# A change to a kernel

A Trainium2 kernel in raw Bass. Each change is traced through the code before it is run; then its result is given, and at the end why.

## The kernel

This version passes the check below.

~~~python
import concourse.bass as bass
from concourse import mybir
from contextlib import ExitStack
F32 = mybir.dt.float32
BF16 = mybir.dt.bfloat16
ALU = mybir.AluOpType
ACT = mybir.ActivationFunctionType
def lstm_then_gru_residual(nc, x, cond, Wx, Wh, b, W_z, U_z, C_z, b_z, W_r, U_r, C_r, b_r, W, U, C, b_h, out):
    N, T, D = x.shape
    P = 128
    assert D == P and Wx.shape[1] == 4 * P and T % 4 == 0 and 4 * N == P
    NG = 4
    L = NG * N
    R = 3 * N
    TG = P // N
    Q = T // TG
    NP = T // 2
    LAG = 3
    x_groups = x.rearrange("b (q t) d -> q t b d", t=TG)
    out_groups = out.rearrange("b (q t) d -> q t b d", t=TG)
    ctx = ExitStack()
    with ctx:
        def sb(name, shape, dt=F32):
            return ctx.enter_context(nc.sbuf_tensor(name, shape, dt))
        def bank(name):
            return ctx.enter_context(nc.psum_tensor(name, [P, 512], F32))
        def sem(name):
            return ctx.enter_context(nc.semaphore(name))
        ident = sb("ident", [P, P])
        ident16 = sb("ident16", [P, P], BF16)
        x_rows = sb("x_rows", [P, Q, D])
        cond_rows = sb("cond_rows", [N, D])
        X2 = sb("X2", [P, T * N])
        condT = sb("condT", [P, N])
        Wx_raw = sb("Wx_raw", [P, NG * P])
        Wh_raw = sb("Wh_raw", [P, NG * P])
        Wx_s = sb("Wx_s", [P, NG * P])
        Wh_s = sb("Wh_s", [P, NG * P])
        gW_raw = sb("gW_raw", [P, 3, P])
        gU_raw = sb("gU_raw", [P, 3, P])
        gC = sb("gC", [P, 3, P])
        gW = sb("gW", [P, 3, P])
        gU = sb("gU", [P, 3, P])
        gb = sb("gb", [P, 3])
        V = sb("V", [P, 3, N])
        V_left = sb("V_left", [P, 2, R])
        V_part = sb("V_part", [P, 3, R], BF16)
        b_rows = sb("b_rows", [96, P])
        b_left = sb("b_left", [96, 2, P])
        b_part = sb("b_part", [96, 3, P], BF16)
        b_stat = sb("b_stat", [96, P], BF16)
        pick32 = sb("pick32", [96, NG])
        pick = sb("pick", [96, 2, NG, N], BF16)
        gates = sb("gates", [P, 2, 5 * N])
        vu = sb("vu", [P, 2, 2 * N])
        th = sb("th", [P, 2, N])
        H = sb("H", [P, 4 * N])
        X1 = sb("X1", [P, 4 * N])
        G = sb("G", [P, 4 * N])
        rz = sb("rz", [P, 2, 2 * N])
        hh = sb("hh", [P, 2, N])
        RH = sb("RH", [P, 2, N])
        An = sb("An", [P, 2, N])
        Pz = sb("Pz", [P, 2, N])
        Y = sb("Y", [P, 4 * N])
        y_rows = sb("y_rows", [P, D])
        warm = sb("warm", [P, 1])
        lstm_ps = [bank("lstm_ps0"), bank("lstm_ps1")]
        gru_ps = [bank("gru_ps0"), bank("gru_ps1")]
        xT_ps = [bank("xT_ps0"), bank("xT_ps1"), bank("xT_ps2")]
        XT_GROUPS = [(0, 1), (1, 4), (4, 8)]
        y_ps = bank("y_ps")
        cond_ps = y_ps
        x0_in = sem("x0_in")
        x_in = sem("x_in")
        cond_in = sem("cond_in")
        wx_in = sem("wx_in")
        wh_in = sem("wh_in")
        b_in = sem("b_in")
        gw_in = sem("gw_in")
        gu_in = sem("gu_in")
        gc_in = sem("gc_in")
        gb_in = sem("gb_in")
        ident_zero = sem("ident_zero")
        ident_ready = sem("ident_ready")
        ident16_ready = sem("ident16_ready")
        b_zero = sem("b_zero")
        pick_step = sem("pick_step")
        pick_ready = sem("pick_ready")
        xT_ready = sem("xT_ready")
        condT_ps_ready = sem("condT_ps_ready")
        x2_ready = sem("x2_ready")
        condT_ready = sem("condT_ready")
        wx_ready = sem("wx_ready")
        wh_ready = sem("wh_ready")
        b_step = sem("b_step")
        b_ready = sem("b_ready")
        gw_ready = sem("gw_ready")
        gu_ready = sem("gu_ready")
        v_ps_ready = sem("v_ps_ready")
        v_step = sem("v_step")
        v_ready = sem("v_ready")
        warm_zero = sem("warm_zero")
        c_ready = sem("c_ready")
        h_ready = sem("h_ready")
        g_ready = sem("g_ready")
        lstm_pre = sem("lstm_pre")
        gates_ready = sem("gates_ready")
        vu_ready = sem("vu_ready")
        th_ready = sem("th_ready")
        rz_pre = sem("rz_pre")
        rz_ready = sem("rz_ready")
        rh_ready = sem("rh_ready")
        hh_pre = sem("hh_pre")
        hh_ready = sem("hh_ready")
        an_ready = sem("an_ready")
        pz_ready = sem("pz_ready")
        x1_ready = sem("x1_ready")
        x1_used = sem("x1_used")
        y_ready = sem("y_ready")
        yT_ready = sem("yT_ready")
        y_rows_ready = sem("y_rows_ready")
        out_done = sem("out_done")
        block = ctx.enter_context(nc.Block())
        def lowest(k, s):
            return TG * k + s if isinstance(k, int) else TG + s
        def highest(k, s):
            return TG * k + s if isinstance(k, int) else TG * (Q - 2) + s
        def run_slots(eng, slot):
            for s in range(TG):
                slot(0, s)
            with eng.Fori(1, Q - 1) as k:
                for s in range(TG):
                    slot(k, s)
            for s in range(TG + LAG):
                slot(Q - 1, s)
        @block.sync
        def _(sp):
            sp.dma_start(x_rows[:, 0, :], x_groups[0]).then_inc(x0_in, 16)
            sp.dma_start(Wh_raw[:, :], Wh).then_inc(wh_in, 16)
            for q in range(1, Q):
                sp.dma_start(x_rows[:, q, :], x_groups[q]).then_inc(x_in, 16)
            for g, w in enumerate((U_r, U_z, U)):
                sp.dma_start(gU_raw[:, g, :], w).then_inc(gu_in, 16)
            def store(q):
                sp.wait_ge(y_rows_ready, q + 1)
                sp.dma_start(out_groups[q], y_rows[:, :]).then_inc(out_done, 16)
            with sp.Fori(0, Q) as q:
                sp.wait_ge(y_rows_ready, q + 1)
                sp.dma_start(out_groups[bass.ds(q, 1)], y_rows[:, :]).then_inc(out_done, 16)
            sp.wait_ge(out_done, 16 * Q)
        @block.gpsimd
        def _(pool):
            nc.gpsimd.memset(ident[:, :], 0.0).then_inc(ident_zero, 1)
            pool.wait_ge(ident_zero, 1)
            nc.gpsimd.affine_select(out=ident[:, :], in_=ident[:, :], compare_op=ALU.not_equal, fill=1.0,
                                    base=0, pattern=[[-1, P]], channel_multiplier=1).then_inc(ident_ready, 1)
            nc.gpsimd.memset(pick32[:, :], 0.0).then_inc(pick_step, 1)
            for k in range(3):
                pool.wait_ge(pick_step, k + 1)
                nc.gpsimd.affine_select(out=pick32[:, :], in_=pick32[:, :], compare_op=ALU.not_equal,
                                        fill=1.0, base=-32 * k, pattern=[[-1, NG]],
                                        channel_multiplier=1).then_inc(pick_step, 1)
            pool.wait_ge(pick_step, 4)
            for j in range(2):
                for g in range(NG):
                    nc.gpsimd.tensor_scalar(pick[:, j, g, :], pick32[:, g:g + 1].to_broadcast([96, N]),
                                            0.5 if g < 3 else 1.0, None, ALU.mult).then_inc(pick_ready, 1)
            def slot(k, s):
                if s % 2 == 0 and 2 <= lowest(k, s) and highest(k, s) <= T:
                    p = 2 * k + s // 2 - 1
                    pool.wait_ge(h_ready, 2 * p + 3)
                    if lowest(k, s) == 2:
                        pool.wait_ge(x2_ready, 3)
                    if lowest(k, s) >= 4:
                        pool.wait_ge(x1_used, p - 1)
                        pool.wait_ge(y_ready, p - 1)
                    c = (s - 2) % 4 * N
                    nc.gpsimd.tensor_tensor(X1[:, c:c + 2 * N], X2[:, bass.ds(p * (2 * N), 2 * N)],
                                            H[:, c:c + 2 * N], ALU.add).then_inc(x1_ready, 1)
                if s % 2 == 0 and lowest(k, s) >= 4:
                    p = 2 * k + s // 2 - 2
                    pool.wait_ge(g_ready, 2 * p + 3)
                    if s == 0:
                        pool.wait_ge(yT_ready, k - 1)
                    if s == 4 and lowest(k, s) >= 8:
                        pool.wait_ge(yT_ready, k)
                    c = s % 4 * N
                    nc.gpsimd.tensor_tensor(Y[:, c:c + 2 * N], X1[:, c:c + 2 * N], G[:, c:c + 2 * N],
                                            ALU.add).then_inc(y_ready, 1)
            run_slots(pool, slot)
        @block.scalar
        def _(act):
            act.dma_start(cond_rows[:, :], cond).then_inc(cond_in, 16)
            act.dma_start(Wx_raw[:, :], Wx).then_inc(wx_in, 16)
            act.wait_ge(b_zero, 1)
            for k in range(3):
                act.dma_start(b_rows[32 * k:32 * k + NG, :], b.rearrange("(g d) -> g d", g=NG)).then_inc(b_in, 16)
            for g, w in enumerate((C_r, C_z, C)):
                act.dma_start(gC[:, g, :], w).then_inc(gc_in, 16)
            for g, w in enumerate((b_r, b_z, b_h)):
                act.dma_start(gb[:, g:g + 1], w.rearrange("(d a) -> d a", a=1)).then_inc(gb_in, 16)
            for g, w in enumerate((W_r, W_z, W)):
                act.dma_start(gW_raw[:, g, :], w).then_inc(gw_in, 16)
            act.wait_ge(warm_zero, 1)
            nc.scalar.activation(warm[:, :], warm[:, :], ACT.Tanh)
            act.wait_ge(condT_ps_ready, 1)
            nc.scalar.mul(H[:, 3 * N:4 * N], cond_ps[:, 0:N], 2.0).then_inc(h_ready, 1)
            nc.scalar.copy(condT[:, :], cond_ps[:, 0:N]).then_inc(condT_ready, 1)
            def x2_copy(i):
                a, e = XT_GROUPS[i]
                act.wait_ge(xT_ready, i + 1)
                nc.scalar.mul(X2[:, a * P:e * P], xT_ps[i][:, 0:(e - a) * P], 2.0).then_inc(x2_ready, 1)
            x2_copy(0)
            def slot(k, s):
                g = TG * k + s - LAG
                c, gs = s % 2, (s - LAG) % 4
                gru = lowest(k, s) >= LAG
                if gru:
                    act.wait_ge(rz_pre, g + 1)
                    nc.scalar.activation(rz[:, gs % 2, :],
                                         gru_ps[gs // 2][:, gs % 2 * R:gs % 2 * R + 2 * N],
                                         ACT.Tanh).then_inc(rz_ready, 1)
                if highest(k, s) < T:
                    t = TG * k + s
                    act.wait_ge(lstm_pre, t + 1)
                    nc.scalar.activation(gates[:, c, 0:L], lstm_ps[s // 2][:, c * L:(c + 1) * L],
                                         ACT.Tanh).then_inc(gates_ready, 1)
                if gru:
                    act.wait_ge(hh_pre, g + 1)
                    nc.scalar.activation(hh[:, gs % 2, :],
                                         gru_ps[gs // 2][:, gs % 2 * R + 2 * N:gs % 2 * R + 3 * N],
                                         ACT.Tanh).then_inc(hh_ready, 1)
                if highest(k, s) < T:
                    act.wait_ge(c_ready, t + 2)
                    nc.scalar.activation(th[:, c, :], gates[:, 1 - c, L:L + N], ACT.Tanh,
                                         scale=0.5).then_inc(th_ready, 1)
                if lowest(k, s) == highest(k, s) and lowest(k, s) in (0, 1):
                    x2_copy(s + 1)
            run_slots(act, slot)
        @block.vector
        def _(dve):
            nc.vector.memset(b_rows[:, :], 0.0).then_inc(b_zero, 1)
            nc.vector.memset(warm[:, :], 0.0).then_inc(warm_zero, 1)
            nc.vector.memset(gates[:, 0, L:L + N], 0.0).then_inc(c_ready, 1)
            nc.vector.memset(G[:, 3 * N:4 * N], 0.0).then_inc(g_ready, 1)
            dve.wait_ge(ident_ready, 1)
            nc.vector.tensor_copy(ident16[:, :], ident[:, :]).then_inc(ident16_ready, 1)
            def lstm_weights(dst, raw, arrived, ready):
                dve.wait_ge(arrived, 16)
                nc.vector.tensor_scalar(dst[:, 0:3 * P], raw[:, 0:3 * P], 0.25, None, ALU.mult).then_inc(ready, 1)
                nc.vector.tensor_scalar(dst[:, 3 * P:], raw[:, 3 * P:], 0.5, None, ALU.mult).then_inc(ready, 1)
            lstm_weights(Wx_s, Wx_raw, wx_in, wx_ready)
            lstm_weights(Wh_s, Wh_raw, wh_in, wh_ready)
            def split(whole, left, part, step, base):
                nc.vector.tensor_copy(part[:, 0, :], whole).then_inc(step, 1)
                dve.wait_ge(step, base + 1)
                nc.vector.tensor_tensor(left[:, 0, :], whole, part[:, 0, :], ALU.subtract).then_inc(step, 1)
                dve.wait_ge(step, base + 2)
                nc.vector.tensor_copy(part[:, 1, :], left[:, 0, :]).then_inc(step, 1)
                dve.wait_ge(step, base + 3)
                nc.vector.tensor_tensor(left[:, 1, :], left[:, 0, :], part[:, 1, :], ALU.subtract).then_inc(step, 1)
                dve.wait_ge(step, base + 4)
                nc.vector.tensor_copy(part[:, 2, :], left[:, 1, :]).then_inc(step, 1)
                dve.wait_ge(step, base + 5)
            dve.wait_ge(b_in, 48)
            split(b_rows[:, :], b_left, b_part, b_step, 0)
            for k in range(3):
                nc.vector.tensor_copy(b_stat[32 * k:32 * k + 32, :],
                                      b_part[32 * k:32 * k + 32, k, :]).then_inc(b_ready, 1)
            def v_setup():
                dve.wait_ge(gb_in, 48)
                dve.wait_ge(v_ps_ready, 1)
                for g in range(3):
                    nc.vector.tensor_scalar(V[:, g, :], cond_ps[:, 128 + g * N:128 + (g + 1) * N],
                                            gb[:, g:g + 1], 0.5 if g < 2 else 1.0,
                                            ALU.add, ALU.mult).then_inc(v_step, 1)
                dve.wait_ge(v_step, 3)
                split(V[:, :, :].rearrange("p g n -> p (g n)"), V_left, V_part, v_step, 3)
                nc.vector.tensor_copy(V_left[:, 0, 0:1], V_left[:, 1, 0:1]).then_inc(v_ready, 1)
            def gru_weights():
                dve.wait_ge(gw_in, 48)
                nc.vector.tensor_scalar(gW[:, 0:2, :], gW_raw[:, 0:2, :], 0.25, None, ALU.mult).then_inc(gw_ready, 1)
                nc.vector.tensor_scalar(gW[:, 2, :], gW_raw[:, 2, :], 0.5, None, ALU.mult).then_inc(gw_ready, 1)
                dve.wait_ge(gu_in, 48)
                nc.vector.tensor_scalar(gU[:, :, :], gU_raw[:, :, :], 0.25, None, ALU.mult).then_inc(gu_ready, 1)
            def slot(k, s):
                g = TG * k + s - LAG
                c, gs = s % 2, (s - LAG) % 4
                gc = gs * N
                gprev = (gs - 1) % 4 * N
                gru = lowest(k, s) >= LAG
                lstm = highest(k, s) < T
                if gru:
                    dve.wait_ge(rz_ready, g + 1)
                    dve.wait_ge(g_ready, g + 1)
                    nc.vector.scalar_tensor_tensor(out=RH[:, gs % 2, :], in0=rz[:, gs % 2, 0:N], scalar=1.0,
                                                   in1=G[:, gprev:gprev + N], op0=ALU.add,
                                                   op1=ALU.mult).then_inc(rh_ready, 1)
                    nc.vector.scalar_tensor_tensor(out=An[:, gs % 2, :], in0=rz[:, gs % 2, N:2 * N], scalar=-1.0,
                                                   in1=G[:, gprev:gprev + N], op0=ALU.add,
                                                   op1=ALU.mult).then_inc(an_ready, 1)
                if lstm:
                    t = TG * k + s
                    dve.wait_ge(gates_ready, t + 1)
                    dve.wait_ge(c_ready, t + 1)
                    nc.vector.scalar_tensor_tensor(out=vu[:, c, :], in0=gates[:, c, 0:2 * N], scalar=1.0,
                                                   in1=gates[:, c, 3 * N:5 * N], op0=ALU.add,
                                                   op1=ALU.mult).then_inc(vu_ready, 1)
                    dve.wait_ge(vu_ready, t + 1)
                    nc.vector.scalar_tensor_tensor(out=gates[:, 1 - c, L:L + N], in0=vu[:, c, N:2 * N], scalar=0.5,
                                                   in1=vu[:, c, 0:N], op0=ALU.mult,
                                                   op1=ALU.add).then_inc(c_ready, 1)
                if gru:
                    dve.wait_ge(hh_ready, g + 1)
                    nc.vector.scalar_tensor_tensor(out=Pz[:, gs % 2, :], in0=rz[:, gs % 2, N:2 * N], scalar=1.0,
                                                   in1=hh[:, gs % 2, :], op0=ALU.add,
                                                   op1=ALU.mult).then_inc(pz_ready, 1)
                    dve.wait_ge(an_ready, g + 1)
                    dve.wait_ge(pz_ready, g + 1)
                    nc.vector.scalar_tensor_tensor(out=G[:, gc:gc + N], in0=An[:, gs % 2, :], scalar=-0.5,
                                                   in1=Pz[:, gs % 2, :], op0=ALU.mult,
                                                   op1=ALU.add).then_inc(g_ready, 1)
                if lstm:
                    dve.wait_ge(th_ready, t + 1)
                    nc.vector.scalar_tensor_tensor(out=H[:, s % 4 * N:(s % 4 + 1) * N], in0=gates[:, c, 2 * N:3 * N],
                                                   scalar=1.0, in1=th[:, c, :], op0=ALU.add,
                                                   op1=ALU.mult).then_inc(h_ready, 1)
                if lowest(k, s) == 0:
                    v_setup()
                    gru_weights()
                if s == 3 and lowest(k, s) >= 7:
                    y_out(k - 1)
            def y_out(q):
                dve.wait_ge(yT_ready, q + 1)
                if not isinstance(q, int) or q >= 1:
                    dve.wait_ge(out_done, 16 * q)
                nc.vector.tensor_scalar(y_rows[:, :], y_ps[:, 0:P], 0.5, None, ALU.mult).then_inc(y_rows_ready, 1)
            run_slots(dve, slot)
            y_out(Q - 1)
        @block.tensor
        def _(pe):
            def mm(out_, lhsT, rhs, start=False):
                return nc.tensor.matmul(out_, lhsT, rhs, start=start, stop=False, skip_group_check=True)
            def x_transpose(i):
                a, e = XT_GROUPS[i]
                pe.wait_ge(x0_in if i == 0 else x_in, 16 if i == 0 else 16 * (Q - 1))
                for q in range(a, e):
                    last = nc.tensor.transpose(xT_ps[i][:, (q - a) * P:(q - a + 1) * P], x_rows[:, q, :], ident[:, :])
                last.then_inc(xT_ready, 1)
            def pair_cols(ps, width, g):
                return ps[:, 0:2 * width].rearrange("p (j w) -> p j w", j=2)[:, :, g * N:(g + 1) * N]
            def lstm_bias(p, b_):
                mm(lstm_ps[b_][:, 0:2 * L], b_stat[:, :], pick[:, :, :, :].rearrange("p j g n -> p (j g n)"), start=True)
            def lstm_x(p, b_, gs):
                for g in gs:
                    mm(pair_cols(lstm_ps[b_], L, g), Wx_s[:, g * P:(g + 1) * P], X2[:, bass.ds(p * (2 * N), 2 * N)])
            def gru_const(b_):
                for k in range(3):
                    mm(gru_ps[b_][:, 0:2 * R], ident16[:, :], V_part[:, k:k + 1, :].to_broadcast([P, 2, R]),
                       start=(k == 0))
            pe.wait_ge(ident_ready, 1)
            pe.wait_ge(cond_in, 16)
            nc.tensor.transpose(cond_ps[:, 0:N], cond_rows[:, :], ident[0:N, 0:N]).then_inc(condT_ps_ready, 1)
            x_transpose(0)
            pe.wait_ge(b_ready, 3)
            pe.wait_ge(pick_ready, 2 * NG)
            lstm_bias(0, 0)
            pe.wait_ge(wx_ready, 2)
            pe.wait_ge(x2_ready, 1)
            lstm_x(0, 0, range(NG))
            pe.wait_ge(wh_ready, 2)
            def slot(k, s):
                t = TG * k + s
                c, gs = s % 2, (s - LAG) % 4
                if highest(k, s) < T:
                    pe.wait_ge(h_ready, t + 1)
                    hp = (s - 1) % 4 * N
                    for g in range(NG):
                        last = mm(lstm_ps[s // 2][:, c * L + g * N:c * L + (g + 1) * N],
                                  Wh_s[:, g * P:(g + 1) * P], H[:, hp:hp + N])
                    last.then_inc(lstm_pre, 1)
                if lowest(k, s) == 0:
                    pe.wait_ge(gc_in, 48)
                    pe.wait_ge(condT_ready, 1)
                    for g in range(3):
                        last = nc.tensor.matmul(cond_ps[:, 128 + g * N:128 + (g + 1) * N], gC[:, g, :], condT[:, :],
                                                start=(g == 0), stop=True, skip_group_check=True)
                    last.then_inc(v_ps_ready, 1)
                    x_transpose(1)
                if lowest(k, s) == 1:
                    x_transpose(2)
                if lowest(k, s) >= LAG:
                    pe.wait_ge(rh_ready, t - LAG + 1)
                    mm(gru_ps[gs // 2][:, gs % 2 * R + 2 * N:gs % 2 * R + 3 * N], gU[:, 2, :],
                       RH[:, gs % 2, :]).then_inc(hh_pre, 1)
                if highest(k, s) < T - 2:
                    p = 2 * k + s // 2 + 1
                    if lowest(k, s) == 2:
                        pe.wait_ge(x2_ready, 3)
                    if s % 2 == 0:
                        if lowest(k, s) >= 2:
                            pe.wait_ge(gates_ready, t)
                        lstm_bias(p, (s // 2 + 1) % 2)
                        lstm_x(p, (s // 2 + 1) % 2, [0])
                    else:
                        lstm_x(p, (s // 2 + 1) % 2, [1, 2, 3])
                if s % 2 == 1 and highest(k, s) < T:
                    if lowest(k, s) == 1:
                        pe.wait_ge(ident16_ready, 1)
                        pe.wait_ge(v_ready, 1)
                    if lowest(k, s) >= 5:
                        pe.wait_ge(hh_ready, t - 3)
                    gru_const(s // 2 % 2)
                if s % 2 == 0 and 2 <= lowest(k, s) and highest(k, s) <= T:
                    p = 2 * k + s // 2 - 1
                    if lowest(k, s) == 2:
                        pe.wait_ge(gw_ready, 2)
                        pe.wait_ge(gu_ready, 1)
                    pe.wait_ge(x1_ready, p + 1)
                    a = (s - 2) % 4 * N
                    for g in range(3):
                        last = mm(pair_cols(gru_ps[(s // 2 - 1) % 2], R, g), gW[:, g, :], X1[:, a:a + 2 * N])
                    last.then_inc(x1_used, 1)
                if s == 3 and lowest(k, s) >= 7:
                    y_transpose(k - 1)
                if lowest(k, s) >= 2 and highest(k, s) < T + 2:
                    g2 = (s - 2) % 4
                    pe.wait_ge(g_ready, t - 1)
                    gp = (g2 - 1) % 4 * N
                    for g in range(2):
                        last = mm(gru_ps[g2 // 2][:, g2 % 2 * R + g * N:g2 % 2 * R + (g + 1) * N], gU[:, g, :],
                                  G[:, gp:gp + N])
                    last.then_inc(rz_pre, 1)
            def y_transpose(q):
                pe.wait_ge(y_ready, 2 * q + 2)
                if not isinstance(q, int) or q >= 1:
                    pe.wait_ge(y_rows_ready, q)
                nc.tensor.transpose(y_ps[:, 0:P], Y[:, :], ident[:, :]).then_inc(yT_ready, 1)
            run_slots(pe, slot)
            y_transpose(Q - 1)
_INS = ['x', 'cond_1024', 'L0_cond_Wx', 'L0_cond_Wh', 'L0_cond_b',
        'L1_cond_W_z', 'L1_cond_U_z', 'L1_cond_C_z', 'L1_cond_b_z',
        'L1_cond_W_r', 'L1_cond_U_r', 'L1_cond_C_r', 'L1_cond_b_r',
        'L1_cond_W', 'L1_cond_U', 'L1_cond_C', 'L1_cond_b']
def kernel(**inputs):
    import numpy as _np
    import concourse.bacc as _bacc
    from concourse import mybir as _mybir
    from concourse.bass_utils import run_bass_kernel_spmd as _run
    nc = _bacc.Bacc("TRN2", target_bir_lowering=False, num_devices=1)
    arrays, args = {}, []
    for name in _INS:
        a = _np.ascontiguousarray(inputs[name])
        arrays[f"in_{name}_dram"] = a
        args.append(nc.dram_tensor(f"in_{name}_dram", a.shape, _mybir.dt.from_np(a.dtype), kind="ExternalInput").ap())
    args.append(nc.dram_tensor("out_0_dram", inputs["x"].shape, _mybir.dt.float32, kind="ExternalOutput").ap())
    lstm_then_gru_residual(nc, *args)
    r = _run(nc, [arrays], core_ids=[0])
    return r.results[0]["out_0_dram"]
~~~

## The check

Each version is built for the chip and then run in the instruction-level simulator with its race detector on. The run must end, and the outputs must be finite and agree with the reference within bounds. A version can fail by a data race, a semaphore race, a deadlock, NaN or inf, wrong values, a read of memory that it has not written, or a refusal by the build. The simulator fills memory that was never written with NaN and refuses most reads of bytes that still belong to an earlier tile.

## Change 1, to the kernel above

~~~diff
--- before.py
+++ after.py
@@ -16,6 +16,7 @@
     Q = T // TG
     NP = T // 2
     LAG = 3
+    HEAD = 2
     x_groups = x.rearrange("b (q t) d -> q t b d", t=TG)
     out_groups = out.rearrange("b (q t) d -> q t b d", t=TG)
     ctx = ExitStack()
@@ -123,13 +124,14 @@
         out_done = sem("out_done")
         block = ctx.enter_context(nc.Block())
         def lowest(k, s):
-            return TG * k + s if isinstance(k, int) else TG + s
+            return TG * k + s if isinstance(k, int) else TG * HEAD + s
         def highest(k, s):
             return TG * k + s if isinstance(k, int) else TG * (Q - 2) + s
         def run_slots(eng, slot):
-            for s in range(TG):
-                slot(0, s)
-            with eng.Fori(1, Q - 1) as k:
+            for k in range(HEAD):
+                for s in range(TG):
+                    slot(k, s)
+            with eng.Fori(HEAD, Q - 1) as k:
                 for s in range(TG):
                     slot(k, s)
             for s in range(TG + LAG):
~~~

### Trace

1. The diff, hunk by hunk.
   - Hunk 1 adds the Python constant `HEAD = 2`. It touches no buffer.
   - Hunk 2a makes `lowest` for a symbolic `k` return `TG * HEAD + s` instead of `TG + s`.
   - Hunk 2b makes `run_slots` emit `slot(0, s)` and `slot(1, s)` in Python, then `eng.Fori(HEAD, Q - 1)`.
   - All four compute streams (pool, act, dve, pe) use `run_slots`. The store loop `sp.Fori(0, Q)` does not.

2. Sizes. `4 * N == P` gives N = 32, so TG = 128 // 32 = 4. `XT_GROUPS` ends at 8 and X2 is read up to T*N columns, so Q = 8 and T = 32. The old schedule was k = 0 unrolled, k = 1..6 looped and k = 7 with 7 slots. The new one is k = 0, 1 unrolled, k = 2..6 looped and k = 7 with 7 slots. Each slot appears once, in the same order. The name `k` is local to `run_slots`, and no slot closure reads it.

3. Does the new `lowest` change which branches the loop body emits? It was 4..7 for s = 0..3 and is now 8..11. Its tests are `== 0`, `== 1`, `== 2`, `== highest(k, s)` together with `in (0, 1)`, `>= 2`, `>= LAG`, `>= 4`, `>= 5` (odd s only, so 5 and 7), `>= 7` (s == 3 only) and `>= 8` (s == 4 only). Both ranges answer every one alike inside the loop, because `s == 4` exists only in the tail. `highest` is untouched: at most 27 in the loop, below T - 2 = 30.

4. Does unrolled k = 1 emit the same work as the old first trip? `lowest(1, s)` is 4..7, the value the old loop used. `highest(1, s)` becomes 4..7 rather than 24..27; its tests `< 32`, `< 30`, `<= 32`, `< 34` hold for both. The act condition `lowest(k, s) == highest(k, s) and lowest(k, s) in (0, 1)` now has equality, but 4..7 is not in (0, 1), so no second `x2_copy` appears. `v_setup` and the x transposes stay at k = 0.

5. A real difference appears at `isinstance(q, int)`. At k = 1, s = 3, `y_transpose(0)` and `y_out(0)` receive an integer q = 0, so `pe.wait_ge(y_rows_ready, q)` and `dve.wait_ge(out_done, 16 * q)` are dropped. Were they guarding something? They were waits for 0, which are always met. Before `y_transpose(0)` y_ps holds the cond transpose and the V products. Their readers still order ahead: v_setup on the DVE queue precedes the pe wait `v_ready`, 1, and act's copy is covered by `condT_ready`. `y_ready` 2 still orders Y ahead of the transpose. `y_rows` has no earlier writer or store at q = 0.

6. The next pass, k = 2, is symbolic: q = 1. The tensor stream waits `y_rows_ready` 1 and the vector stream waits `out_done` 16, so y_ps is not overwritten before its copy and y_rows is not overwritten before store 0 lands. At the last loop trip k = 6, q = 5, the waits are 5 and 80. The tail's q = 6 takes the waits too, and `y_out(7)` waits 112.

7. Could the pool's now-literal waits be a problem? At k = 1, s = 0, p = 2*1 + 0 - 1 = 1: `h_ready` 5, `x1_used` 0, `y_ready` 0. The Y block has p = 0, `g_ready` 3, and `yT_ready` 0. A literal wait for zero is trivially true, equal to the register value on the old trip. At s = 2: p = 2, waits `h_ready` 7, `x1_used` 1, `y_ready` 1; X1 columns 0..63 are reused only after pair 0 was consumed by pe and Y. That is the ring protection as before.

8. Integer addressing for k = 1: `bass.ds(p * (2 * N), 2 * N)` with p = 1 covers 64..127, and p = 2 covers 128..191. On pe, `lstm_x` at s = 0 uses p = 2*1 + 0 + 1 = 3, columns 192..255. X2 spans 1024 columns and `x2_ready` 3 was awaited at s = 2 of k = 0. Integer p is already a form used by slots of k = 0 and k = 7.

9. Bank alternation depends on s, not on k. `lstm_bias(p, (s // 2 + 1) % 2)` at k = 1, s = 0 picks bank 1 and waits `gates_ready` 4, so the previous pair is read. `gru_const` at s = 1 waits `hh_ready` 5 - 3 = 2, both groups of bank 0. Those values equal the old first trip, and the starts that clear the bank follow the same reads.

10. Crossing into the loop: k = 2, s = 0 gives t = 8, `h_ready` 9; all eight LSTM steps plus the cond seed have incremented by then. No counter is reset at the boundary. The code grows by four slots per engine, with no new SBUF, PSUM or semaphore.

11. The schedule and its conditions come out equivalent. The riskiest point is the dropped pair of waits at q = 0; they are closed by being waits for zero, with `y_ready` 2 and `yT_ready` 1 still present. The forecast is a pass.

Verdict before the run: it passes the check (chance of passing: 96 in 100).

### Result

The version passed the check.

## Why change 1 passed

A near version deadlocked:

~~~text
DeadlockException: Deadlock detected!
simulate(): machine quiescent with 22 timeline(s) still parked — deadlock:
  Core 0: DVE waits for ACT, ACT waits for PE, PE waits for DVE.
  The program has branches, so an instruction said to be still to come may never run.
  Core 0: DVE is stuck at I-430 (EventSemaphore, just before kernel.py:297): rz_ready (Sem138) is 1 and must be >= 6. ACT I-244 (Activation, kernel.py:221) would add 1, but ACT is stuck at it; 10 more instructions would add to it.
[cut]
~~~

From that version to this one:

~~~diff
--- before.py
+++ after.py
@@ -17,4 +17,5 @@
     NP = T // 2
     LAG = 3
+    HEAD = 2
     x_groups = x.rearrange("b (q t) d -> q t b d", t=TG)
     out_groups = out.rearrange("b (q t) d -> q t b d", t=TG)
@@ -124,11 +125,12 @@
         block = ctx.enter_context(nc.Block())
         def lowest(k, s):
-            return TG * k + s if isinstance(k, int) else TG + s
+            return TG * k + s if isinstance(k, int) else TG * HEAD + s
         def highest(k, s):
             return TG * k + s if isinstance(k, int) else TG * (Q - 2) + s
         def run_slots(eng, slot):
-            for s in range(TG):
-                slot(0, s)
-            with eng.Fori(2, Q - 1) as k:
+            for k in range(HEAD):
+                for s in range(TG):
+                    slot(k, s)
+            with eng.Fori(HEAD, Q - 1) as k:
                 for s in range(TG):
                     slot(k, s)
~~~

The easiest break is a gap between the unrolled passes and the loop: the running wait values of a slot are computed from `k` (some setup waits, such as `x2_ready` 3, are constants), while the semaphores only count instructions that ran. `for k in range(HEAD):` and `eng.Fori(HEAD, Q - 1)` share one bound, so passes 0, 1, 2 follow without a hole. `lowest` with `TG * HEAD + s` fits that start, and its branch tests answer alike for 4..7 and 8..11.

The near version emitted only `slot(0, s)` and then `eng.Fori(2, Q - 1)`, so pass 1 never ran. At k = 2, s = 0 the vector stream has g = 8 - 3 = 5 and waits `rz_ready` for 6. Only slot 3 of pass 0 had added, so it is 1, as the message prints. ACT I-244, likely the `rz` activation, then needs `rz_pre` 6, but pass 0 gives 2. The tensor stream likely stands at `pe.wait_ge(h_ready, t + 1)`, 9 against 1 + 4 = 5, which the vector stream must raise. That is the printed DVE, ACT, PE cycle.

The deciding rule comes from the code: a wait target in slot k presumes that all earlier slots were issued. The message shows the consequence.

On a chip. No chip run of this version is shown, and a pass in the simulator leaves that open.

The trace in hindsight. The forecast was right. Step 2 decided it (each slot once, in the same order), supported by step 3 for the branches and step 10 for the crossing, `h_ready` 9 after eight steps plus the seed. Recounted: q = 5 waits 5 and 80, `y_out(7)` waits 112, pool p = 1 waits `h_ready` 5, and `gru_const` at t = 5 waits `hh_ready` 2. Step 2's Q = 8 is inferred from `XT_GROUPS`, as the input shapes are not printed. The result settles the doubt in step 5: dropping the two waits for zero at q = 0 costs nothing in the simulator.

To carry over. When loop trips are peeled into Python, check that the unrolled range ends exactly where the loop starts on every engine, since waits computed from the index presume the increments of all earlier trips. Check too that the branch bounds give the same answers for the new first trip.
